# Two graph attention layers on 384 nodes with residuals and normalisation

A Trainium2 kernel in raw Bass, and a series of changes to it. Each change is traced through the code, then its result is given.

The kernel streams 61 weight chunks through `w_raw` (3 slots); scalar rounds each into `w_hi` and vector stores the remainder in `w_lo` (4 slots each), so that PE forms each weight product from three matmuls. PE projects into PSUM banks, scalar evacuates the high part and vector the low part, paced by `proj_done`, `evac_hi` and `evac_lo`. Meanwhile gpsimd scatters edge weights, counts and scores into DRAM tables, which sync and gpsimd first fill from `far`, `diag` and `init_mask`. Sixteen masked attention heads follow, then a four-head layer over edge scores, with residuals kept in `xn`. Most large buffers share one arena at fixed offsets, so semaphores must order each new user of an address behind the earlier one.

## The inputs

The reference program's inputs, by name, type and shape:

~~~text
x: float32 [384, 1024]
src: int32 [6528]
dst: int32 [6528]
edge_type_5: int32 [6528]
L0_gnn_edge_type_weights: float32 [4]
L0_gnn_wq: float32 [1024, 1024]
L0_gnn_bq: float32 [1024]
L0_gnn_wk: float32 [1024, 1024]
L0_gnn_bk: float32 [1024]
L0_gnn_wv: float32 [1024, 1024]
L0_gnn_bv: float32 [1024]
L0_gnn_wiq: float32 [1024, 1024]
L0_gnn_biq: float32 [1024]
L0_gnn_wik: float32 [1024, 1024]
L0_gnn_bik: float32 [1024]
L0_gnn_wiv: float32 [1024, 1024]
L0_gnn_biv: float32 [1024]
L0_gnn_wo: float32 [1024, 1024]
L0_gnn_bo: float32 [1024]
L1_gnn_rms_w: float32 [1024]
L1_gnn_W_down: float32 [1024, 256]
L1_gnn_Wl: float32 [256, 256]
L1_gnn_Wr: float32 [256, 256]
L1_gnn_att: float32 [4, 64]
L1_gnn_W_up: float32 [256, 1024]
~~~

## The kernel

This version passes the check below. Parts that the changes do not touch are left out, as marked.

~~~python
from contextlib import ExitStack
import numpy as np
import concourse.bass as bass
from concourse import mybir
F32 = mybir.dt.float32
F32R = mybir.dt.float32r
I32 = mybir.dt.int32
U32 = mybir.dt.uint32
BF16 = mybir.dt.bfloat16
ALU = mybir.AluOpType
ACT = mybir.ActivationFunctionType
AX = mybir.AxisListType
P = 128
N = 384
NT = N // P
F = 1024
FT = F // P
H0, D0 = 16, 64
SCALE0 = 1.0 / 8.0
H1, D1 = 4, 64
HID = H1 * D1
HG = HID + H1
E = 6528
ET = E // P
GT = 3
EG = ET // GT
MASK_TILES = 26
MASK_LAG = 13
NN = N * N
FAR = -2.0e37
SLOPE = 0.2
EPS_LN = 1e-5
EPS_RMS = 1e-6
EPS_DEN = 1e-16
V0, V2_, K0, K2_, Q0, Q2_, O0, DOWN, LR, UP, CHUNKS = 0, 8, 16, 24, 32, 40, 48, 56, 58, 59, 61
XP = 4
RAW = 3
RING = 4
AHEAD = 3
FT_ORDER = [6, 7, 0, 1, 2, 3, 4, 5]
BQ, BK, BV, BIQ, BIK, RMSW = range(6)
def evac_number(g):
    if g < V2_:
        return g
    if g < O0:
        return g - 8
    return 40 + g - DOWN
def gnn(nc, w_stream, xT, x, cols, biv, bo, etw, att, edges, srcL, dstL, out):
    ctx = ExitStack()
    with ctx:
        def sb(name, shape, dt):
            return ctx.enter_context(nc.sbuf_tensor(name, shape, dt))
        def sem(name):
            return ctx.enter_context(nc.semaphore(name))
        psum = ctx.enter_context(nc.psum_tensor("psum", [P, 8, 512], F32))
        bank = [psum[:, i, :] for i in range(8)]
        tab_mask = [nc.dram_tensor(f"tab_mask{i}", [NN + P, 1], F32, kind="Internal").ap() for i in range(2)]
        tab_count = nc.dram_tensor("tab_count", [NN + P, 1], F32, kind="Internal").ap()
        tab_score = [nc.dram_tensor(f"tab_score{i}", [NN + P, H1], F32, kind="Internal").ap() for i in range(2)]
        w_raw = sb("w_raw", [P, RAW, F], F32)
        w_hi = sb("w_hi", [P, RING, F], F32R)
        w_lo = sb("w_lo", [P, RING, F], F32R)
        xn = sb("xn", [P, NT, F], F32)
        colv = sb("colv", [P, 6, FT], F32)
        ident = sb("ident", [P, P], F32)
        ident_r = sb("ident_r", [P, P], F32R)
# ... lines 67 to 79 left out
        wtmp = sb("wtmp", [P, ET], F32)
        same = sb("same", [P, ET], F32)
        later = sb("later", [P, ET], F32)
        keep = sb("keep", [P, ET], F32)
# ... lines 84 to 96 left out
        K = 1024
        ARENA = 138 * K
        base = nc.sbuf_base
        ctx.enter_context(nc.sbuf_tensor("arena", [P, ARENA // 4], F32))
        def at(name, offset, shape, dt):
            return nc.alloc_sbuf_tensor_at(name, shape, dt, offset=base + offset)
        xT_hi = at("xT_hi", 0, [P, FT, N], F32R)
        xT_lo = at("xT_lo", 12 * K, [P, FT, N], F32R)
        oT_hi = at("oT_hi", 0, [P, FT, N], F32R)
        oT_lo = at("oT_lo", 12 * K, [P, FT, N], F32R)
        a_hi = at("a_hi", 24 * K, [P, FT, N], F32R)
        a_lo = at("a_lo", 36 * K, [P, FT, N], F32R)
        k2_hi = at("k2_hi", 48 * K, [P, FT, N], F32R)
        k2_lo = at("k2_lo", 60 * K, [P, FT, N], F32R)
        v2_hi = at("v2_hi", 72 * K, [P, NT, F], F32R)
        v2_lo = at("v2_lo", 84 * K, [P, NT, F], F32R)
        q2_hi = at("q2_hi", 96 * K, [P, 2, N], F32R)
        q2_lo = at("q2_lo", 99 * K, [P, 2, N], F32R)
        s_buf = at("s_buf", 102 * K, [P, 2, NT, N], F32)
        pt_hi = at("pt_hi", 111 * K, [P, 2, NT, N], F32R)
        pt_lo = at("pt_lo", 120 * K, [P, 2, NT, N], F32R)
        mask = at("mask", 129 * K, [P, NT, N], F32)
        bias_row = at("bias_row", 134 * K, [P, F], F32)
        eq = at("eq", 96 * K, [P, 2, GT, P], BF16)
        eql = at("eql", 98 * K, [P, GT, P], BF16)
        eq_copy = at("eq_copy", 99 * K, [P, 2, GT, P], BF16)
        xT_raw = at("xT_raw", 102 * K, [P, FT, N], F32)
        diag = at("diag", 114 * K, [P, NT, N], F32)
        init_mask = at("init_mask", 119 * K, [P, NT, N], F32)
        far = at("far", 48 * K, [P, NN * H1 // P], F32)
        mask_more = at("mask_more", 102 * K, [P, NT, N], F32)
        onehot = at("onehot", 0, [P, 2, 2 * NT, GT * P], F32R)
        h_hi = at("h_hi", 18 * K, [P, 2, N], F32R)
        h_lo = at("h_lo", 21 * K, [P, 2, N], F32R)
        o2_hi = at("o2_hi", 0, [P, 2, N], F32R)
        o2_lo = at("o2_lo", 3 * K, [P, 2, N], F32R)
        b_hi = at("b_hi", 24 * K, [P, FT, N], F32R)
        b_lo = at("b_lo", 36 * K, [P, FT, N], F32R)
        src_row = at("src_row", 48 * K, [P, E], I32)
        dst_row = at("dst_row", 48 * K + 4 * E, [P, E], I32)
        lr_hi = at("lr_hi", 102 * K, [P, NT, 2, HG], F32R)
        lr_lo = at("lr_lo", 109 * K, [P, NT, 2, HG], F32R)
        xs = at("xs", 116 * K, [P, NT, F], F32)
        z_buf = at("z_buf", 116 * K, [P, 2, GT, HID], F32)
        za_buf = at("za_buf", 122 * K, [P, 2, GT, HID], F32)
        att_row = at("att_row", 134 * K, [P, HID], F32)
        sc0 = at("sc0", 24 * K, [P, NT, N * H1], F32)
# ... lines 144 to 147 left out
        x_loaded = [sem(f"x_loaded{i}") for i in range(XP)]
        xn_loaded = sem("xn_loaded")
        small_loaded = sem("small_loaded")
        biv_loaded = sem("biv_loaded")
        bo_loaded = sem("bo_loaded")
        att_loaded = sem("att_loaded")
        w_loaded = [sem(f"w_loaded{i}") for i in range(RAW)]
# ... lines 155 to 160 left out
        proj_done = sem("proj_done")
        v2_done = sem("v2_done")
        v2_sum = sem("v2_sum")
        v2_hi_ready = sem("v2_hi_ready")
# ... lines 165 to 174 left out
        eq_ready = sem("eq_ready")
        same_ready = sem("same_ready")
        idx_ready = sem("idx_ready")
        init_ready = sem("init_ready")
        far_ready = sem("far_ready")
        tab_filled = sem("tab_filled")
        count_filled = sem("count_filled")
        score_filled = sem("score_filled")
# ... lines 183 to 185 left out
        count_loaded = sem("count_loaded")
        xb_ready = sem("xb_ready")
        dve_step = sem("dve_step")
        qk_done = sem("qk_done")
# ... lines 190 to 219 left out
        exp1_done = sem("exp1_done")
        sum1_ready = sem("sum1_ready")
        p1_ready = sem("p1_ready")
        t1_done = sem("t1_done")
        at_hi_ready = sem("at_hi_ready")
        at_lo_ready = sem("at_lo_ready")
        av1_done = sem("av1_done")
        o2_hi_ready = sem("o2_hi_ready")
        o2_lo_ready = sem("o2_lo_ready")
        up_done = sem("up_done")
        x2_ready = sem("x2_ready")
        stored = sem("stored")
        block = ctx.enter_context(nc.Block())
        def tile_ahead(h):
            return 1 if h == 0 else h // 2 + 1 if h % 2 == 1 and 1 < h < H0 - 1 else None
        def rows(h):
            return slice(64 * (h % 2), 64 * (h % 2) + 64)
        def xT_raw_sum(i):
            return xT_raw[:].rearrange("p k n -> p (k n)")[:, 512 * i:512 * i + 512]
        def wait_used(eng, g):
            if V2_ <= g < K0:
                eng.wait_ge(v2_done, g - V2_ + 1 if g < K0 - 1 else FT + NT - 1)
            elif O0 <= g < O0 + RING:
                eng.wait_ge(out0_part, g - O0 + 1)
            elif O0 + RING <= g < DOWN:
                eng.wait_ge(out0_done, 2 * NT)
            elif g == LR:
                eng.wait_ge(lr_done, NT)
            else:
                eng.wait_ge(proj_done, evac_number(g) + 1)
        @block.sync
        def _(eng):
            def load_chunk(g):
                if g >= RAW:
                    eng.wait_ge(w_hi_ready, g - RAW + 1)
                    eng.wait_ge(w_lo_ready, g - RAW + 1)
                eng.dma_start(w_raw[:, g % RAW, :], w_stream[g]).then_inc(w_loaded[g % RAW], 16)
            for c in range(XP):
                s = slice(2 * c, 2 * c + 2)
                eng.dma_start(xT_raw[:, s, :], xT[:, s, :]).then_inc(x_loaded[c], 16)
                if c == 0:
                    load_chunk(0)
                    eng.dma_start(ints[:], edges).then_inc(small_loaded, 16)
# ... lines 263 to 265 left out
            for g in range(2, CHUNKS):
                if g == V2_ + 1:
                    eng.dma_start(bias_row[:], biv.partition_broadcast(P)).then_inc(biv_loaded, 16)
                if g == V2_ + 2:
                    eng.wait_ge(consts, 3)
                    eng.dma_start(tab_count[0:NN, :].rearrange("(r p m) o -> p r (m o)", p=P, m=N), diag[:]) \
                       .then_inc(count_filled, 16)
                    eng.dma_start(tab_count[NN:NN + P, :], diag[:, 0, 0:1]).then_inc(count_filled, 16)
                if V2_ + 4 <= g < V2_ + 6:
                    eng.wait_ge(far_ready, 1)
                    eng.dma_start(tab_score[g - V2_ - 4][0:NN, :].rearrange("(p m) h -> p (m h)", p=P), far[:]) \
                       .then_inc(score_filled, 16)
                if g == V2_ + 6:
                    eng.dma_start(xn[:], x.rearrange("(r p) f -> p r f", p=P)).then_inc(xn_loaded, 16)
                if g == Q0:
                    eng.wait_ge(v2_sum, 6)
                    eng.dma_start(bias_row[:], bo.partition_broadcast(P)).then_inc(bo_loaded, 16)
                load_chunk(g)
                if g == DOWN + 1:
                    eng.wait_ge(av_done, H0)
                    eng.dma_start(src_row[:], srcL.partition_broadcast(P)).then_inc(rows_loaded, 16)
                    eng.dma_start(dst_row[:], dstL.partition_broadcast(P)).then_inc(rows_loaded, 16)
                    eng.wait_ge(xb_ready, 1)
                    eng.dma_start(att_row[:], att.partition_broadcast(P)).then_inc(att_loaded, 16)
            for i in range(2):
# ... lines 291 to 296 left out
            for r in range(NT):
                eng.wait_ge(x2_ready, r + 1)
                eng.dma_start(out[r * P:(r + 1) * P, :], xn[:, r, :]).then_inc(stored, 16)
            eng.wait_ge(stored, 16 * NT)
        @block.gpsimd
        def _(eng):
# ... lines 303 to 321 left out
            eng.dma_start(tab_mask[1][0:NN, :].rearrange("(p m) o -> p (m o)", p=P), far[:, 0:NN // P]) \
               .then_inc(tab_filled, 16)
            eng.memset(far[:, NN // P:], FAR).then_inc(far_ready, 1)
            eng.wait_ge(init_ready, 1)
            eng.dma_start(tab_mask[0][0:NN, :].rearrange("(r p m) o -> p r (m o)", p=P, m=N), init_mask[:]) \
               .then_inc(tab_filled, 16)
            eng.wait_ge(tab_filled, 32)
            for step in range(MASK_LAG + ET - MASK_TILES):
                for i, t in enumerate((step, MASK_TILES + step - MASK_LAG)):
                    first, end = (0, MASK_TILES) if i == 0 else (MASK_TILES, ET)
                    if not first <= t < end:
                        continue
                    eng.wait_ge(idx_ready, t // GT + 1)
                    if t > first:
                        eng.wait_ge(mask_put[i], 16 * (t - first))
                    eng.indirect_dma_start(tab_mask[i], bass.IndirectOffsetOnAxis(ap=idx0[:, t:t + 1].bitcast(U32), axis=0),
                                           wedge[:, t:t + 1], None).then_inc(mask_put[i], 16)
            eng.wait_ge(mask_put[0], 16 * MASK_TILES)
            eng.wait_ge(mask_put[1], 16 * (ET - MASK_TILES))
            eng.wait_ge(v2_lo_ready, 6)
            for i, dst in enumerate((mask, mask_more)):
                eng.dma_start(dst[:], tab_mask[i][0:NN, :].rearrange("(r p m) o -> p r (m o)", p=P, m=N)) \
                   .then_inc(mask_loaded, 16)
            eng.wait_ge(count_filled, 32)
            eng.wait_ge(same_ready, EG)
            for t in range(ET):
                if t >= 1:
                    eng.wait_ge(count_put, 16 * t)
                eng.indirect_dma_start(tab_count, bass.IndirectOffsetOnAxis(ap=idx1[:, t:t + 1].bitcast(U32), axis=0),
                                       same[:, t:t + 1], None, compute_op=ALU.add).then_inc(count_put, 16)
            eng.wait_ge(count_put, 16 * ET)
            eng.dma_start(count[:], tab_count[0:NN, :].rearrange("(r p m) o -> p r (m o)", p=P, m=N)) \
               .then_inc(count_loaded, 16)
            eng.wait_ge(score_filled, 32)
            eng.wait_ge(xn_loaded, 16)
            eng.wait_ge(bo_loaded, 16)
            for r in range(NT):
                ins = eng.tensor_tensor(xn[:, r, :], xn[:, r, :], bias_row[:], ALU.add)
            ins.then_inc(xb_ready, 1)
            for t in range(NT + ET):
                if t % GT == 0:
                    eng.wait_ge(score_ready, t // GT + 1)
                if t >= 2:
                    eng.wait_ge(score_put[t % 2], 16 * (t // 2))
                ix = self_idx[:, t:t + 1] if t < NT else idx1[:, t - NT:t - NT + 1]
                eng.indirect_dma_start(tab_score[t % 2], bass.IndirectOffsetOnAxis(ap=ix.bitcast(U32), axis=0),
                                       score_e[:, t, :], None).then_inc(score_put[t % 2], 16)
        @block.scalar
        def _(eng):
            def split(g):
                if g >= CHUNKS:
                    return
                eng.wait_ge(w_loaded[g % RAW], 16 * (g // RAW + 1))
                if g >= RING:
                    wait_used(eng, g - RING)
                eng.activation(w_hi[:, g % RING, :], w_raw[:, g % RAW, :], ACT.Copy).then_inc(w_hi_ready, 1)
            def evac(g, dst, bias):
                n = evac_number(g)
                eng.wait_ge(proj_done, n + 1)
                eng.activation(dst, bank[n % 2][:, 0:N], ACT.Identity, bias=bias).then_inc(evac_hi, 1)
            def count_same(j):
                eng.wait_ge(eq_ready, j + 1)
                if j >= 2:
                    eng.wait_ge(same_ready, j - 1)
                for i in range(GT):
                    t = GT * j + i
                    ins = eng.activation(eq_copy[:, j % 2, i, :], eq[:, j % 2, i, :], ACT.Copy, accum_out=same[:, t:t + 1])
                ins.then_inc(same_ready, 1)
            for c in range(XP):
                s = slice(2 * c, 2 * c + 2)
                eng.wait_ge(x_loaded[c], 16)
                eng.activation(xT_hi[:, s, :], xT_raw[:, s, :], ACT.Copy).then_inc(xhi_ready, 1)
                if c == 0:
                    split(0)
            for g in range(1, AHEAD):
                split(g)
            eng.wait_ge(softplus_in, 1)
            eng.activation(sp[:, 1, :], sp[:, 0, :], ACT.Exp, scale=-1.0).then_inc(act_step, 1)
            eng.wait_ge(act_step, 1)
            eng.activation(sp[:, 2, :], sp[:, 1, :], ACT.Ln, bias=1.0).then_inc(softplus_log, 1)
            eng.wait_ge(small_loaded, 48)
            for g in range(V0, V2_):
                split(g + AHEAD)
                evac(g, a_hi[:, g - V0, :], colv[:, BV, g - V0:g - V0 + 1])
                if g > V0:
                    count_same(g - V0 - 1)
            for g in range(V2_, K0):
                split(g + AHEAD)
                count_same(g - V0 - 1)
            for i, g in enumerate(range(K0, K2_)):
                split(g + AHEAD)
                if i < 6:
                    eng.wait_ge(v2_sum, i + 1)
                    r, c = divmod(i, 2)
                    eng.activation(v2_hi[:, r, 512 * c:512 * c + 512], xT_raw_sum(i), ACT.Copy).then_inc(v2_hi_ready, 1)
                evac(g, a_hi[:, g - K0, :], colv[:, BK, g - K0:g - K0 + 1])
                if g - V0 - 1 < EG:
                    count_same(g - V0 - 1)
            eng.wait_ge(tab_filled, 32)
            eng.wait_ge(score_filled, 32)
            for g in range(K2_, Q0):
                split(g + AHEAD)
                evac(g, k2_hi[:, g - K2_, :], colv[:, BIK, g - K2_:g - K2_ + 1])
            for g in range(Q0, Q2_):
                split(g + AHEAD)
                evac(g, a_hi[:, g - Q0, :], colv[:, BQ, g - Q0:g - Q0 + 1])
            split(Q2_ + AHEAD)
            evac(Q2_, q2_hi[:, 0, :], colv[:, BIQ, 0:1])
            def out_hi(k):
                eng.wait_ge(av_done, k + 1)
                eng.activation(oT_hi[rows(k), k // 2, :], bank[7][rows(k), 0:N], ACT.Copy).then_inc(oT_hi_ready, 1)
            def prob_hi(k, i):
                c = NT * k + i
                eng.wait_ge(t_done, c + 1)
                eng.activation(pt_hi[:, k % 2, i, :], bank[5 + c % 2][:, 0:N], ACT.Copy).then_inc(pt_hi_ready, 1)
            def exponential(h, r):
                eng.wait_ge(s_ready, NT * h + r + 1)
                eng.activation(s_buf[:, h % 2, r, :], s_buf[:, h % 2, r, :], ACT.Exp, scale=-1.0,
                               bias=neg_max[:, h, r:r + 1], accum_out=row_sum[:, h, r:r + 1]).then_inc(exp_done, 1)
            for h in range(H0 + 1):
                if h >= 2:
# ... lines 443 to 465 left out
            for n, ft in enumerate(FT_ORDER):
                eng.wait_ge(bt_done, n + 1)
                eng.activation(b_hi[:, ft, :], bank[ft][:, 0:N], ACT.Copy, scale=colv[:, RMSW, ft:ft + 1]).then_inc(b_hi_ready, 1)
            split(LR)
            split(UP)
            for f in range(2):
                eng.wait_ge(proj_done, evac_number(DOWN + f) + 1)
                eng.activation(h_hi[:, f, :], bank[6 + f][:, 0:N], ACT.Copy).then_inc(evac_hi, 1)
            split(UP + 1)
            for r in range(NT):
                eng.wait_ge(lr_done, r + 1)
                eng.activation(lr_hi[:, r, :, 0:HID], bank[2 + r].rearrange("p (s f) -> p s f", s=2), ACT.Copy) \
                   .then_inc(lr_hi_ready, 1)
                eng.wait_ge(g_ready, r + 1)
                eng.activation(lr_hi[:, r, :, HID:HG], g_att[:, r, :].rearrange("p (s h) -> p s h", s=2), ACT.Copy) \
                   .then_inc(lr_hi_ready, 1)
            for g in range(EG + 1):
# ... lines 483 to 488 left out
            def exponential1(r):
                eng.wait_ge(max1_ready, r + 1)
                for h in range(H1):
                    eng.activation(p1[:, r, h, :], sc0[:, r, :].rearrange("p (s h) -> p h s", h=H1)[:, h, :], ACT.Exp,
                                   bias=m1[:, r, 1, h:h + 1]).then_inc(exp1_done, 1)
            def normalise1(r):
                eng.wait_ge(sum1_ready, r + 1)
                for h in range(H1):
                    eng.activation(p1[:, r, h, :], p1[:, r, h, :], ACT.Copy, scale=m1[:, r, 3, h:h + 1]).then_inc(p1_ready, 1)
            exponential1(0)
            exponential1(1)
# ... lines 500 to 503 left out
            for h in range(H1 + 1):
                if h < H1:
                    for i in range(NT):
                        c = NT * h + i
                        eng.wait_ge(t1_done, c + 1)
                        if h >= 2:
                            eng.wait_ge(av1_done, h - 1)
                        eng.activation(at_hi[:, h % 2, i, :], bank[c % 4][:, 0:N], ACT.Copy).then_inc(at_hi_ready, 1)
                if h >= 1:
                    k = h - 1
                    eng.wait_ge(av1_done, k + 1)
                    eng.activation(o2_hi[rows(k), k // 2, :], bank[6 + k % 2][rows(k), 0:N], ACT.Copy).then_inc(o2_hi_ready, 1)
            for r in range(NT):
                eng.wait_ge(var_ready, NT + r + 1)
                eng.activation(st1[:, r, 2:3], st1[:, r, 0:1], ACT.Sqrt).then_inc(std_ready, 1)
        @block.vector
        def _(eng):
            steps = [0]
            def link(ins):
                steps[0] += 1
                ins.then_inc(dve_step, 1)
                eng.wait_ge(dve_step, steps[0])
            def split(g):
                if g >= CHUNKS:
                    return
                eng.wait_ge(w_hi_ready, g + 1)
                eng.tensor_tensor(w_lo[:, g % RING, :], w_raw[:, g % RAW, :], w_hi[:, g % RING, :].bitcast(F32),
                                  ALU.subtract).then_inc(w_lo_ready, 1)
            def evac(g, dst, hi, bias):
                n = evac_number(g)
                eng.wait_ge(evac_hi, n + 1)
                eng.scalar_tensor_tensor(out=dst, in0=bank[n % 2][:, 0:N], scalar=bias, in1=hi.bitcast(F32),
                                         op0=ALU.add, op1=ALU.subtract).then_inc(evac_lo, 1)
            def dedupe(j):
                if j >= EG:
# ... lines 539 to 542 left out
                if j >= 2:
                    eng.wait_ge(same_ready, j - 1)
                eng.tensor_tensor(eq[:, j % 2, :, :], b, key0[:, s].unsqueeze(2).to_broadcast([P, GT, P]),
                                  ALU.is_equal).then_inc(eq_ready, 1)
# ... lines 547 to 553 left out
                eng.tensor_scalar(idx0[:, s], gap[:, 0, s], dump_row[:, 0:1], None, ALU.add)
                eng.tensor_scalar(idx1[:, s], gap[:, 1, s], dump_row[:, 0:1], None, ALU.add).then_inc(idx_ready, 1)
            for c in range(XP):
                s = slice(2 * c, 2 * c + 2)
# ... lines 558 to 566 left out
            eng.scalar_tensor_tensor(out=key0[:], in0=srcf[:], scalar=float(N), in1=dstf[:], op0=ALU.mult,
                                     op1=ALU.add).then_inc(keys_ready, 1)
            link(eng.scalar_tensor_tensor(out=key1[:], in0=dstf[:], scalar=float(N), in1=srcf[:], op0=ALU.mult,
                                          op1=ALU.add))
            eng.scalar_tensor_tensor(out=sp[:, 0, :], in0=w4[:], scalar=-1.0, in1=w4[:], op0=ALU.mult,
                                     op1=ALU.max).then_inc(softplus_in, 1)
# ... lines 573 to 577 left out
            link(eng.scalar_tensor_tensor(out=sp[:, 3, :], in0=w4[:], scalar=0.0, in1=sp[:, 2, :], op0=ALU.max,
                                          op1=ALU.add))
            link(eng.tensor_scalar(sp[:, 2, :], sp[:, 3, :], 1.0 / SCALE0, None, ALU.mult))
            link(eng.tensor_scalar(init_mask[:], diag[:], -FAR, FAR, ALU.mult, ALU.add))
            eng.scalar_tensor_tensor(out=init_mask[:], in0=diag[:], scalar=sp[:, 2, 3:4], in1=init_mask[:],
                                     op0=ALU.mult, op1=ALU.add).then_inc(init_ready, 1)
            eng.tensor_scalar(gap[:, 0, :], key0[:], dump_row[:, 0:1], None, ALU.subtract)
            eng.tensor_scalar(gap[:, 1, :], key1[:], dump_row[:, 0:1], None, ALU.subtract)
            link(eng.tensor_scalar(wedge[:], typf[:], 0.0, sp[:, 2, 3:4], ALU.is_equal, ALU.mult))
            for k in range(1, 5):
                link(eng.tensor_scalar(wtmp[:], typf[:], float(k), sp[:, 2, k - 1:k], ALU.is_equal, ALU.mult))
                link(eng.tensor_tensor(wedge[:], wedge[:], wtmp[:], ALU.add))
            for g in range(V0, V2_):
                split(g + AHEAD)
                if g > V0:
                    dedupe(g - V0 - 1)
                evac(g, a_lo[:, g - V0, :], a_hi[:, g - V0, :], colv[:, BV, g - V0:g - V0 + 1])
            for g in range(V2_, K0):
                split(g + AHEAD)
                dedupe(g - V0 - 1)
            def v2_add(i):
                r, c = divmod(i, 2)
                eng.wait_ge(v2_done, FT + r)
                eng.tensor_tensor(xT_raw_sum(i), bank[i], bias_row[:, 512 * c:512 * c + 512], ALU.add).then_inc(v2_sum, 1)
            def v2_low(i):
                r, c = divmod(i, 2)
                eng.wait_ge(v2_hi_ready, i + 1)
                eng.tensor_tensor(v2_lo[:, r, 512 * c:512 * c + 512], xT_raw_sum(i),
                                  v2_hi[:, r, 512 * c:512 * c + 512].bitcast(F32), ALU.subtract).then_inc(v2_lo_ready, 1)
            eng.wait_ge(biv_loaded, 16)
            v2_add(0)
            v2_add(1)
            for i, g in enumerate(range(K0, K2_)):
                split(g + AHEAD)
                dedupe(g - V0 - 1)
                if i + 2 < 6:
                    v2_add(i + 2)
                if 1 <= i <= 6:
                    v2_low(i - 1)
                evac(g, a_lo[:, g - K0, :], a_hi[:, g - K0, :], colv[:, BK, g - K0:g - K0 + 1])
            eng.wait_ge(tab_filled, 32)
            eng.wait_ge(score_filled, 32)
            for g in range(K2_, Q0):
                split(g + AHEAD)
                evac(g, k2_lo[:, g - K2_, :], k2_hi[:, g - K2_, :], colv[:, BIK, g - K2_:g - K2_ + 1])
            for g in range(Q0, Q2_):
                split(g + AHEAD)
                evac(g, a_lo[:, g - Q0, :], a_hi[:, g - Q0, :], colv[:, BQ, g - Q0:g - Q0 + 1])
                if Q2_ - NT <= g:
                    r = g - Q2_ + NT
                    eng.wait_ge(mask_loaded, 32)
                    link(eng.scalar_tensor_tensor(out=mask[:, r, :], in0=mask_more[:, r, :], scalar=FAR, in1=mask[:, r, :],
                                                  op0=ALU.is_equal, op1=ALU.mult))
                    link(eng.scalar_tensor_tensor(out=mask_more[:, r, :], in0=mask_more[:, r, :], scalar=FAR,
                                                  in1=mask_more[:, r, :], op0=ALU.not_equal, op1=ALU.mult))
                    link(eng.tensor_tensor(mask[:, r, :], mask[:, r, :], mask_more[:, r, :], ALU.add))
            split(Q2_ + AHEAD)
            evac(Q2_, q2_lo[:, 0, :], q2_hi[:, 0, :], colv[:, BIQ, 0:1])
            def out_lo(k):
                eng.wait_ge(oT_hi_ready, k + 1)
                eng.tensor_tensor(oT_lo[rows(k), k // 2, :], bank[7][rows(k), 0:N],
                                  oT_hi[rows(k), k // 2, :].bitcast(F32), ALU.subtract).then_inc(oT_lo_ready, 1)
            def prob_lo(k, i):
                c = NT * k + i
                eng.wait_ge(pt_hi_ready, c + 1)
                eng.tensor_tensor(pt_lo[:, k % 2, i, :], bank[5 + c % 2][:, 0:N], pt_hi[:, k % 2, i, :].bitcast(F32),
                                  ALU.subtract).then_inc(pt_lo_ready, 1)
            def score(h, r):
                eng.wait_ge(qk_done, NT * h + r + 1)
                eng.tensor_tensor_reduce(s_buf[:, h % 2, r, :], bank[2 + r][:, 0:N], mask[:, r, :], -SCALE0,
                                         -FAR, ALU.add, ALU.min, neg_max[:, h, r:r + 1]).then_inc(s_ready, 1)
            for h in range(H0 + 1):
                if h >= 2:
# ... lines 651 to 662 left out
                if h < H0:
                    eng.wait_ge(exp_done, NT * (h + 1))
                    link(eng.reciprocal(inv_sum[:, h, :], row_sum[:, h, :]))
                    for r in range(NT):
                        ins = eng.tensor_scalar(s_buf[:, h % 2, r, :], s_buf[:, h % 2, r, :], inv_sum[:, h, r:r + 1],
                                                None, ALU.mult)
                    ins.then_inc(p_ready, 1)
                if (t := tile_ahead(h)) is not None:
                    evac(Q2_ + t, q2_lo[:, t % 2, :], q2_hi[:, t % 2, :], colv[:, BIQ, t:t + 1])
# ... lines 672 to 676 left out
            def residual(r, done):
                for c in range(2):
                    eng.wait_ge(done, 2 * r + c + 1)
                    s = slice(512 * c, 512 * c + 512)
                    link(eng.tensor_tensor(xn[:, r, s], bank[2 * r + c], xn[:, r, s], ALU.add))
                    ins = eng.bn_stats(stats[:, r, c, :], xn[:, r, s])
                link(ins)
                link(eng.bn_aggr(mv[:, r, :], stats[:, r, :, :]))
            eng.wait_ge(xb_ready, 1)
            for r in range(NT):
                residual(r, out0_done)
                link(eng.tensor_scalar(st1[:, r, 0:1], mv[:, r, 1:2], EPS_LN, None, ALU.add))
                eng.scalar_tensor_tensor(out=st1[:, r, 1:2], in0=st1[:, r, 0:1], scalar=EPS_RMS, in1=mv[:, r, 1:2],
                                         op0=ALU.mult, op1=ALU.add).then_inc(var_ready, 1)
                eng.wait_ge(std_ready, r + 1)
                link(eng.reciprocal(st1[:, r, 4:6], st1[:, r, 2:4]))
# ... lines 693 to 696 left out
            def onehots(g):
                if g >= EG:
                    return
                if g >= 2:
                    eng.wait_ge(msg_done, GT * g)
                for s, row in enumerate((src_row, dst_row)):
                    for r in range(NT):
                        ins = eng.tensor_scalar(onehot[:, g % 2, NT * s + r, :], row[:, GT * P * g:GT * P * (g + 1)],
                                                node_id[:, r:r + 1], None, ALU.is_equal)
                ins.then_inc(onehot_ready, 1)
            for n, ft in enumerate(FT_ORDER):
                eng.wait_ge(b_hi_ready, n + 1)
# ... lines 709 to 717 left out
            for r in range(NT):
# ... lines 719 to 721 left out
                eng.tensor_reduce(g_att[:, r, :], za_buf[:, 0, 0:2, :].rearrange("p s (h d) -> p (s h) d", h=H1),
                                  AX.X, ALU.add).then_inc(g_ready, 1)
                eng.wait_ge(lr_hi_ready, 2 * r + 2)
                eng.tensor_tensor(lr_lo[:, r, :, 0:HID], bank[2 + r].rearrange("p (s f) -> p s f", s=2),
# ... lines 726 to 735 left out
            for g in range(EG + 1):
# ... lines 737 to 739 left out
                ins = eng.tensor_tensor(za_buf[:, g % 2, :, :], z_buf[:, g % 2, :, :],
                                        att_row[:].unsqueeze(1).to_broadcast([P, GT, HID]), ALU.mult)
                ins.then_inc(z_used, 1)
                eng.wait_ge(z_used, g + 1)
                link(eng.tensor_reduce(score_e[:, GT * g:GT * g + GT, :],
# ... lines 745 to 749 left out
            def maxima1(r):
                eng.wait_ge(scores_loaded[r], 32)
                link(eng.tensor_tensor(sc0[:, r, :], sc0[:, r, :], sc1[:, r, :], ALU.max))
                link(eng.tensor_reduce(m1[:, r, 0, :], sc0[:, r, :].rearrange("p (s h) -> p h s", h=H1), AX.X, ALU.max))
                eng.tensor_scalar(m1[:, r, 1, :], m1[:, r, 0, :], -1.0, None, ALU.mult).then_inc(max1_ready, 1)
            def sums1(r):
                for h in range(H1):
                    eng.wait_ge(exp1_done, H1 * r + h + 1)
                    ins = eng.tensor_tensor_reduce(p1[:, r, h, :], p1[:, r, h, :], count[:, r, :], 1.0, 0.0,
                                                   ALU.mult, ALU.add, m1[:, r, 2, h:h + 1])
                link(ins)
                link(eng.tensor_scalar(m1[:, r, 2, :], m1[:, r, 2, :], EPS_DEN, None, ALU.add))
                eng.reciprocal(m1[:, r, 3, :], m1[:, r, 2, :]).then_inc(sum1_ready, 1)
# ... lines 763 to 781 left out
            for r in range(NT):
                residual(r, up_done)
                eng.tensor_scalar(st1[:, r, 0:1], mv[:, r, 1:2], EPS_LN, None, ALU.add).then_inc(var_ready, 1)
                eng.wait_ge(std_ready, NT + r + 1)
                link(eng.reciprocal(st1[:, r, 4:5], st1[:, r, 2:3]))
# ... lines 787 to 789 left out
        def _(eng):
            def product(dst, a, b, start, stop):
                eng.matmul(dst, a[0], b[0], start=start, stop=False)
                eng.matmul(dst, a[0], b[1], start=False, stop=False)
                return eng.matmul(dst, a[1], b[0], start=False, stop=stop)
            def chunk(g, f):
                return w_hi[:, g % RING, f], w_lo[:, g % RING, f]
            def wait_chunk(g):
                eng.wait_ge(w_hi_ready, g + 1)
                eng.wait_ge(w_lo_ready, g + 1)
            def free_bank(g):
                n = evac_number(g)
                if n >= 2:
                    eng.wait_ge(evac_lo, n - 1)
            def project(g, src, kts, inputs_evac=None):
                b = bank[evac_number(g) % 2][:, 0:N]
                for kt in kts:
                    if inputs_evac is not None:
                        eng.wait_ge(evac_lo, inputs_evac + kt + 1)
                    mm = product(b, chunk(g, slice(kt * P, kt * P + P)), (src[0][:, kt, :], src[1][:, kt, :]),
                                 kt == 0, kt == FT - 1)
                if kts[-1] == FT - 1:
                    mm.then_inc(proj_done, 1)
            def keyrows(j):
                if j >= EG:
                    return
                if j >= 2:
                    eng.wait_ge(idx_ready, j - 1)
                for i in range(GT):
                    t = GT * j + i
                    mm = eng.matmul(bank[6 + j % 2][:, P * i:P * i + P], key0[:, t:t + 1].to_broadcast([P, P]), ident[:],
                                    start=True, stop=True)
                mm.then_inc(keyrow_ready, 1)
            every = list(range(FT))
            for g in range(V0, V2_):
# ... lines 825 to 834 left out
                keyrows(g - V0)
            eng.wait_ge(evac_lo, FT)
            for g in range(V2_, K0):
                kt = g - V2_
                wait_chunk(g)
                for r in range(NT):
# ... lines 841 to 843 left out
                    if g == K0 - 1 or r == NT - 1:
                        mm.then_inc(v2_done, 1)
                keyrows(g - V0)
            for g in range(K0, K2_):
                wait_chunk(g)
                if g < K0 + 2:
                    eng.wait_ge(v2_sum, g - K0 + 1)
                else:
                    free_bank(g)
# ... lines 853 to 867 left out
            def scores(h):
                t = h // 2
                eng.wait_ge(evac_lo, evac_number(Q2_) + t + 1)
                for r in range(NT):
                    if h >= 1:
                        eng.wait_ge(s_ready, NT * (h - 1) + r + 1)
                    q = (q2_hi[rows(h), t % 2, r * P:r * P + P], q2_lo[rows(h), t % 2, r * P:r * P + P])
                    product(bank[2 + r][:, 0:N], q, (k2_hi[rows(h), t, :], k2_lo[rows(h), t, :]), True, True) \
                        .then_inc(qk_done, 1)
            def turn(k, i):
                c = NT * k + i
                if i == 0:
                    eng.wait_ge(p_ready, k + 1)
                if c >= 2:
                    eng.wait_ge(pt_lo_ready, c - 1)
                for r in range(NT):
                    mm = eng.transpose(bank[5 + c % 2][:, r * P:r * P + P], s_buf[:, k % 2, r, i * P:i * P + P], ident[:])
                mm.then_inc(t_done, 1)
            def weigh(k):
                if k >= 1:
                    eng.wait_ge(oT_lo_ready, k)
                c = slice(k // 2 * P, k // 2 * P + P)
                for i in range(NT):
                    eng.wait_ge(pt_lo_ready, NT * k + i + 1)
                    mm = product(bank[7][:, 0:N], (v2_hi[:, i, c], v2_lo[:, i, c]),
                                 (pt_hi[:, k % 2, i, :], pt_lo[:, k % 2, i, :]), i == 0, i == NT - 1)
                mm.then_inc(av_done, 1)
            def output_part(kt, r, halves=range(2)):
                a = (oT_hi[:, kt, r * P:r * P + P], oT_lo[:, kt, r * P:r * P + P])
                for c in halves:
                    mm = product(bank[2 * r + c], a, chunk(O0 + kt, slice(512 * c, 512 * c + 512)), kt == 0, kt == FT - 1)
                return mm
# ... lines 900 to 945 left out
            for n, kt in enumerate(FT_ORDER):
                for f in range(2):
                    eng.wait_ge(b_lo_ready, min(n + 1 + f, FT))
                    mm = product(bank[6 + f][:, 0:N], chunk(DOWN + f, slice(kt * P, kt * P + P)),
                                 (b_hi[:, kt, :], b_lo[:, kt, :]), n == 0, n == FT - 1)
                    if n == FT - 1:
                        mm.then_inc(proj_done, 1)
            wait_chunk(LR)
            eng.wait_ge(b_lo_ready, FT)
            for r in range(NT):
                for f in range(2):
# ... lines 957 to 1008 left out
def kernel(**inputs):
# ... lines 1010 to 1012 left out
    def by_out_tile(wT):
        i, o = wT.shape
        return wT.reshape(i // P, P, o // P, P).transpose(2, 1, 0, 3).reshape(o // P, P, -1)
    def by_in_tile(wT):
        return wT.reshape(wT.shape[0] // P, P, -1)
# ... lines 1018 to 1037 left out
    args = [nc.dram_tensor(f"in_{k}", v.shape, mybir.dt.from_np(v.dtype), kind="ExternalInput").ap()
            for k, v in arrays.items()]
    out = nc.dram_tensor("out_x", (N, F), F32, kind="ExternalOutput").ap()
# ... lines 1041 to 1044 left out
~~~

## The check

Each version is built for the chip and then run in the instruction-level simulator with its race detector on. The run must end, and the outputs must be finite and agree with the reference within bounds. A version can fail by a data race (a PSUM bank conflict among them), a semaphore race, a deadlock, NaN or inf, wrong values, a read of memory that it has not written, or a refusal by the build. The simulator fills memory that was never written with NaN and refuses most reads of bytes that still belong to an earlier tile.

## Change 1, to the kernel above

~~~diff
--- before.py
+++ after.py
@@ -24,8 +24,8 @@
 ET = E // P
 GT = 3
 EG = ET // GT
-MASK_TILES = 26
-MASK_LAG = 13
+MASK_TILES = 30
+MASK_LAG = 10
 NN = N * N
 FAR = -2.0e37
 SLOPE = 0.2
@@ -342,6 +342,11 @@
             for i, dst in enumerate((mask, mask_more)):
                 eng.dma_start(dst[:], tab_mask[i][0:NN, :].rearrange("(r p m) o -> p r (m o)", p=P, m=N)) \
                    .then_inc(mask_loaded, 16)
+            eng.wait_ge(xn_loaded, 16)
+            eng.wait_ge(bo_loaded, 16)
+            for r in range(NT):
+                ins = eng.tensor_tensor(xn[:, r, :], xn[:, r, :], bias_row[:], ALU.add)
+            ins.then_inc(xb_ready, 1)
             eng.wait_ge(count_filled, 32)
             eng.wait_ge(same_ready, EG)
             for t in range(ET):
~~~

The change moves the mask-scatter split to 30 tiles with a lag of 10, and puts a block that adds `bias_row` to `xn` and increments `xb_ready` on gpsimd ahead of the `tab_count` scatters. Two things are to be checked: whether the step loop still issues every tile of both `tab_mask` chains, and whether `xn` holds `bias_row` exactly once when `xb_ready` releases its waiters.

`ET` is 51, so the loop makes `MASK_LAG + ET - MASK_TILES` = 10 + 51 - 30 = 31 steps. For `i` = 0, t equals step and passes the range test for 0 to 29: 30 tiles. For `i` = 1, t is 20 + step and passes from step 10 to step 30: tiles 30 to 50, which is 21. The closing waits ask for 16 * 30 and 16 * 21, so both chains are complete.

The new block adds `bias_row` to three slices of `xn` and raises `xb_ready` to 1, which releases sync and vector. The old block still stands after `eng.wait_ge(score_filled, 32)`, so gpsimd adds in place again. Its r = 0 instruction reads the slice that the new block's r = 0 wrote. Gpsimd's waits between them are on `count_filled`, `same_ready`, `count_put`, `score_filled`, `xn_loaded` and `bo_loaded`, which count other work.

The Trainium skill's "GPSIMD Engine Reference" says that completion gates only what waits on the instruction's semaphore. The read of `xn` is unordered: a data race. The bias is also added twice, but values are compared only once a run has ended, so the race comes first.

Verdict: it fails with a data race.

Result: the version failed with a data race.

~~~text
RaceCondition: Single-core race (core 0)
READ(xn) without proper synchronization with prior op WRITE(xn) which is Pool instruction #74, but this READ is only synchronized with Pool instructions through #19.
Prior Instruction I-601 :  PL TensorTensor wait:S[bo_loaded]>=16 out=[dt.float32@xn_set:[[3072, 128], [1, 1024]]] in=[dt.float32@xn_set:[[3072, 128], [1, 1024]], dt.float32@bias_row_65_set:[[1024, 128], [1, 1024]]] op=AluOpType.add 
Current Instruction I-814 :  PL TensorTensor wait:S[bo_loaded]>=16 out=[dt.float32@xn_set:[[3072, 128], [1, 1024]]] in=[dt.float32@xn_set:[[3072, 128], [1, 1024]], dt.float32@bias_row_65_set:[[1024, 128], [1, 1024]]] op=AluOpType.add 
~~~

## Change 2, to the kernel above

~~~diff
--- before.py
+++ after.py
@@ -417,7 +417,6 @@
                 evac(g, a_hi[:, g - K0, :], colv[:, BK, g - K0:g - K0 + 1])
                 if g - V0 - 1 < EG:
                     count_same(g - V0 - 1)
-            eng.wait_ge(tab_filled, 32)
             eng.wait_ge(score_filled, 32)
             for g in range(K2_, Q0):
                 split(g + AHEAD)
~~~

The change removes the scalar engine's wait for `tab_filled` to reach 32 before the `K2_` evacuations, and keeps its wait on `score_filled`. Two things are to be checked: whether the DMA from `far` into `tab_mask[1]` is ordered before scalar's first writes of `k2_hi`, and whether vector's own `tab_filled` wait reaches those writes through `evac_lo`, `free_bank` and `proj_done`.

`far` and `k2_hi` both start at 48 KiB of the arena. Gpsimd's DMA into `tab_mask[1]` reads `far[:, 0:NN // P]`, 1152 floats or 4.5 KiB, and adds 16 to `tab_filled`. Scalar's first write, `k2_hi[:, 0, :]`, covers the first 1.5 KiB of that. The kept wait on `score_filled` counts sync's two DMAs into `tab_score`. They follow `far_ready`, raised by the memset of `far[:, NN // P:]`, which comes after the first DMA's issue and does not wait for its completion. The Trainium skill's DMA page gives the transfer's own completion semaphore as the ordering an author has, so `score_filled` proves nothing about this read.

Vector raises `evac_lo` 8 times in the `V0` loop and 8 times in the `K0` loop, all before its own `eng.wait_ge(tab_filled, 32)`. `evac_number(K2_)` is 16, so `free_bank(K2_)` asks for `evac_lo` at 15. Even `proj_done` at 17 cannot rest on the 17th `evac_lo`: that evacuation waits for `evac_hi` at 17, which is the write in question.

Vector's wait therefore does not reach scalar's first write. `k2_hi` is overwritten with the DMA's read of `far` unordered: a data race.

Verdict: it fails with a data race.

Result: the version failed with a data race.

~~~text
RaceCondition: Single-core race (core 0)
WRITE(k2_hi_55) without proper synchronization with prior op READ(far_72) that updates tab_filled to 16, but this WRITE only waited on tab_filled >= 0. The prior op is SDMA packets on SWDGE queue 0 (qPoolDynamic) engines 0,1,2,3,4,5,6,7,8,9,10,11,12,13,14,15 (#0 on engine 0).
Prior Instruction I-336 :  PL DMACopy wait:S[consts]>=3 out=[dt.float32@tab_mask1_set:[[1152, 128], [1, 1152]]] in=[dt.float32@far_72_set:[[4608, 128], [1, 1152]]] queue=qPoolDynamic mode=Copy oob_is_err=True cce_op=AluOpType.bypass single_packet=False ant_dge_precooked=False  update:S[tab_filled]+=16
[cut]
~~~

## Change 3, to the kernel above

~~~diff
--- before.py
+++ after.py
@@ -615,7 +615,6 @@
                 if 1 <= i <= 6:
                     v2_low(i - 1)
                 evac(g, a_lo[:, g - K0, :], a_hi[:, g - K0, :], colv[:, BK, g - K0:g - K0 + 1])
-            eng.wait_ge(tab_filled, 32)
             eng.wait_ge(score_filled, 32)
             for g in range(K2_, Q0):
                 split(g + AHEAD)
~~~

The change removes the vector engine's wait for `tab_filled` to reach 32 before the `K2_` evacuations, and keeps its wait on `score_filled`. Two things are to be checked: whether each vector write of `k2_lo` follows scalar's `tab_filled` wait through `evac_hi`, and whether every later vector write over `far` or `init_mask` is ordered after the DMAs that fill `tab_mask`.

Vector's `evac` waits for `evac_hi` at n + 1, and `evac_number(K2_)` is 16, so the first `k2_lo` write needs 17. Scalar raises `evac_hi` 8 times in its `V0` loop and 8 times in its `K0` loop. The 17th increment belongs to `evac(K2_, ...)`, which scalar reaches after its own `eng.wait_ge(tab_filled, 32)`. Two DMAs add 16 each, so 32 means both have landed. Every `k2_lo` write thus follows them. The `tab_score` DMAs, which read all of `far`, are still covered by vector's `score_filled` wait.

`far` spans 48 to 66 KiB, where vector's next writes are those of `k2_lo`, from 60 KiB. `init_mask` spans 119 to 123.5 KiB. The `v2_add` sums end at 114 KiB, `mask_more` at 106.5 and `s_buf` at 111, so none touches it. `pt_lo`, from 120 KiB, does.

`prob_lo` writes `pt_lo` after `pt_hi_ready`, which scalar raises behind its `tab_filled` wait. Vector has also passed `eng.wait_ge(mask_loaded, 32)` in the `Q0` loop, and gpsimd issues those two loads after its own `eng.wait_ge(tab_filled, 32)`. Each later reuse is ordered behind the fills.

Verdict: it passes the check.

Result: the version passed the check.
